# A change to a kernel

A Trainium2 kernel in raw Bass. Each change is traced through the code before it is run; then its result is given, and at the end why.

## The inputs

From the reference program:

~~~python
kernel_name = 'mk_conv_preact_d2_conv_nchw512_1294a0'
~~~

The reference program's inputs, by name, type and shape:

~~~text
x: float32 [2, 512, 64, 64]
L0_conv_ln_w: float32 [512]
L0_conv_ln_b: float32 [512]
L0_conv_in_proj_w: float32 [2048, 512]
L0_conv_conv_w: float32 [1024, 4]
L0_conv_conv_b: float32 [1024]
L0_conv_x_proj_w: float32 [64, 1024]
L0_conv_dt_proj_w: float32 [1024, 32]
L0_conv_dt_proj_b: float32 [1024]
L0_conv_A_log: float32 [1024, 16]
L0_conv_D_skip: float32 [1024]
L0_conv_out_proj_w: float32 [512, 1024]
L1_conv_m: float32 [1024, 512]
~~~

## The kernel

This version passes the check below. Parts that the changes do not touch are left out, as marked.

~~~python
from contextlib import ExitStack
import concourse.bass as bass
from concourse import mybir
F32 = mybir.dt.float32
F32R = mybir.dt.float32r
U32 = mybir.dt.uint32
ALU = mybir.AluOpType
ACT = mybir.ActivationFunctionType
AXX = mybir.AxisListType.X
P = 128
NB = 2
L = 64 * 64
T = 512
NJ = L // T
NG = NB * NJ
# ... lines 16 to 18 left out
KD = DI // P
NS = 16
RANK = 32
TAPS = 4
HIST = TAPS - 1
# ... lines 24 to 30 left out
DELTA, DU, U, Z = range(4)
# ... lines 32 to 40 left out
def split_matmul(nc, out, lhs, rhs, start, stop):
    nc.tensor.matmul(out, lhs[0], rhs[0], start=start, stop=False)
    nc.tensor.matmul(out, lhs[1], rhs[0], start=False, stop=False)
    return nc.tensor.matmul(out, lhs[0], rhs[1], start=False, stop=stop)
def group_params(nc, tag, keep, stats, scale, shift, early=()):
    n = NB * KC
# ... lines 47 to 91 left out
def setup(nc, keep, d):
    with ExitStack() as ctx:
# ... lines 94 to 114 left out
        def _(sp):
            sp.dma_start(wf[:], d.w_in).then_inc(weights, 16)
            with sp.Fori(0, NB * KC // 4) as i:
# ... lines 118 to 121 left out
        def _(pool):
# ... lines 123 to 125 left out
            for row in (0, 64):
                pool.dma_start(keep.w_dt[row:row + RANK, :], d.w_dt).then_inc(consts, 16)
                pool.dma_start(keep.w_dt[row + RANK:row + RANK + 1, :], d.b_dt).then_inc(consts, 16)
        @block.scalar
        def _(act):
# ... lines 131 to 134 left out
            for k in range(KC):
                nc.scalar.activation(keep.w_in[0][:, k, :], wf[:, k, :], ACT.Copy, scale=lnw[:, k:k + 1]).then_inc(high, 1)
# ... lines 137 to 139 left out
        def _(pe):
            pe.wait_ge(norm_w, 32)
            pe.wait_ge(weights, 16)
            for m in range(2 * KD):
                for k in range(KC):
                    last = nc.tensor.matmul(bias_ps[:, m:m + 1], wf[:, k, m * P:(m + 1) * P], lnb[:, k:k + 1],
                                            start=(k == 0), stop=(k == KC - 1))
            last.then_inc(bias_done, 1)
        @block.vector
        def _(dve):
            nc.vector.memset(keep.gn_eps[:], GN_EPS).then_inc(eps_set, 1)
            nc.vector.memset(keep.mean_w[:], 1.0 / DIM).then_inc(eps_set, 1)
            dve.sem_inc(stats_done, 4)
            dve.wait_ge(norm_w, 32)
            for k in range(KC):
                dve.wait_ge(high, k + 1)
                nc.vector.scalar_tensor_tensor(keep.w_in[1][:, k, :], wf[:, k, :], lnw[:, k:k + 1],
                                               keep.w_in[0][:, k, :].bitcast(F32), ALU.mult, ALU.subtract).then_inc(rest, 1)
            with dve.Fori(0, NB * KC // 4) as i:
                for s in range(4):
                    dve.wait_ge(x_tile[s], 16 * i + 16)
                    for j in range(NJ):
                        last = nc.vector.bn_stats(keep.stats[:, 4 * i + s, j, :], xt[:, s, j * T:(j + 1) * T])
                    last.then_inc(stats_done, 1)
            dve.wait_ge(bias_done, 1)
            nc.vector.tensor_copy(keep.b_in[:], bias_ps[:, 0:2 * KD]).then_inc(rest, 1)
            dve.wait_ge(exp_done, 1)
            nc.vector.tensor_scalar(keep.neg_a[:], alog[:], -1.0, None, ALU.mult).then_inc(rest, 1)
            dve.wait_ge(rest, KC + 2)
# ... lines 169 to 174 stand in the diff
        sd = w.sb("sd", [P, T])
        rs = w.sb("rs", [P, T])
        xn = [w.sb("xn_hi", [P, KC, T], F32R), w.sb("xn_lo", [P, KC, T], F32R)]
        xr = w.sb("xr", [P, 4, HIST + T])
        hist = w.sb("hist", [P, KD, HIST])
        u = w.sb("u", [P, KD, T])
        z = w.sb("z", [P, 4, T])
        delta = w.sb("delta", [P, KD, T])
        du = w.sb("du", [P, KD, T])
# ... lines 184 to 189 left out
        mm = w.ps("mm", [P, RING, T])
# ... lines 191 to 206 left out
        s_mm = w.sem("block_projected")
        s_xr = w.sem("xr_done")
# ... lines 209 to 212 left out
        s_u = w.sem("u_done")
        s_z = w.sem("z_done")
# ... lines 215 to 217 left out
        s_ab = w.sem("abs_done")
        s_rl = w.sem("relu_done")
# ... lines 220 to 225 left out
        s_du = w.sem("du_done")
        s_zero = w.sem("hist_zeroed")
        st_u = [w.sem(f"u_stored{i}") for i in range(2)]
        st_z = [w.sem(f"z_stored{i}") for i in range(2)]
        st_dl = [w.sem(f"delta_stored{i}") for i in range(2)]
        st_du = [w.sem(f"du_stored{i}") for i in range(2)]
# ... lines 232 to 238 stand in the diff
                with eng.Fori(0, NJ - peeled) as j:
                    main(b, j, lambda n: (b, j + n))
                for j in range(NJ - peeled, NJ):
                    main(b, j, lambda n: divmod(b * NJ + j + n, NJ) if b * NJ + j + n < NG else None)
        @block.sync
        def _(sp):
            def load(b, j, g):
                sp.wait_ge(s_xl, KC * g)
                sp.dma_start(v[:], x_view[b, j]).then_inc(s_x, 16)
            def store(g, tile, what, h, done):
                sp.dma_start(d.spill[g][:, 4 * h:4 * h + 4, what, :], tile[:, 4 * h:4 * h + 4, :]).then_inc(done[h], 16)
            def store_z(g, q):
# ... lines 251 to 281 stand in the diff
                sp.wait_ge(s, 32 * NG + 16)
            sp.wait_ge(st_bc, 32 * NG + 32)
        @block.gpsimd
        def _(pool):
            def main(b, j, after):
                g = b * NJ + j
                for m in range(KD):
                    n = KD * g + m
                    pool.wait_ge(s_r, 2 * g + m // 4 + 1)
                    pool.wait_ge(s_ln, 2 * g + m // 4 + 1)
                    nc.gpsimd.tensor_tensor(du[:, m, :], du[:, m, :], r[:, m % 4, :], ALU.subtract).then_inc(s_c1, 1)
                    pool.wait_ge(s_c1, n + 5)
                    nc.gpsimd.tensor_tensor(du[:, m, :], du[:, m, :], e[:, m, :], ALU.add).then_inc(s_c2, 1)
                    pool.wait_ge(s_rl, n + 1 + KD)
                    pool.wait_ge(s_c2, n + 1 + KD)
                    nc.gpsimd.tensor_tensor(delta[:, m, :], delta[:, m, :], du[:, m, :], ALU.add).then_inc(s_dl, 1)
                    pool.wait_ge(s_dl, n + 1)
                    nc.gpsimd.tensor_tensor(du[:, m, :], u[:, m, :], delta[:, m, :], ALU.mult).then_inc(s_du, 1)
            pool.sem_inc(s_c1, 4)
            pool.sem_inc(s_c2, KD)
            pool.sem_inc(s_du, KD)
            chunks(pool, lambda: None, main)
        @block.scalar
        def _(act):
            def norm_v(b, g):
                act.wait_ge(s_x, 16 * g + 16)
                for k in range(KC):
                    c = b * KC + k
                    last = nc.scalar.activation(v[:, k, :], v[:, k, :], ACT.Identity,
                                                bias=keep.shift[:, c:c + 1], scale=keep.scale[:, c:c + 1])
                last.then_inc(s_v, 1)
            def square(g):
                act.wait_ge(s_vc, g + 1)
                act.wait_ge(s_var, g + 1)
                nc.scalar.activation(sq[:], v[:], ACT.Square).then_inc(s_sq, 1)
            def root(g):
                act.wait_ge(s_var, g + 2)
                act.wait_ge(s_rs, g + 1)
# ... lines 320 to 328 stand in the diff
                act.wait_ge(s_cv, n + 5)
                act.wait_ge(s_du, n + 1)
                if m % 4 == 0:
# ... lines 332 to 347 stand in the diff
                nc.scalar.activation(e[:, rows, :], e[:, rows, :], ACT.Exp, scale=-1.0).then_inc(s_e, 1)
                act.wait_ge(s_e, 2 * g + h + 1)
                act.wait_ge(st_du[h], 16 * g + 16)
                nc.scalar.activation(du[:, rows, :], e[:, rows, :], ACT.Ln, bias=1.0).then_inc(s_ln, 1)
            def prologue():
                norm_v(0, 0)
# ... lines 354 to 365 stand in the diff
                    if m == 4 and after(1):
                        square(g + 1)
                    if m == 5 and after(1):
                        root(g + 1)
                silu_u(g, KD - 1)
# ... lines 371 to 381 stand in the diff
            act.sem_inc(s_z, 4)
            act.sem_inc(s_dt, 1)
            act.sem_inc(s_ab, KD)
            chunks(act, prologue, main)
        @block.tensor
        def _(pe):
            def mean(g):
                pe.wait_ge(s_pre, 2 * g + 1)
                pe.wait_ge(s_rs, g + 1)
                nc.tensor.matmul(st_ps[:], keep.mean_w[:], half[:, 0, :], start=True, stop=True).then_inc(s_mu, 1)
# ... lines 392 to 428 stand in the diff
                        var(g + 1)
                pe.wait_ge(s_dt, g + 1)
                for m in range(KD):
# ... lines 432 to 448 stand in the diff
        def _(dve):
            nc.vector.memset(ones[:], 0.0).then_inc(s_zero, 1)
            nc.vector.memset(hist[:], 0.0).then_inc(s_zero, 1)
            dve.wait_ge(s_zero, 2)
            for row in (RANK, 64 + RANK):
                nc.vector.memset(ones[row:row + 1, :], 1.0).then_inc(s_one, 1)
            dve.sem_inc(s_rs, 1)
            dve.sem_inc(s_rl, KD)
            dve.sem_inc(s_cv, 4)
            dve.sem_inc(s_out, KD)
# ... lines 459 to 464 left out
            def add_values(g):
                dve.wait_ge(s_v, g + 1)
                dve.wait_ge(s_var, g + 1)
                add_blocks(v, 2 * g)
            def add_squares(g):
                dve.wait_ge(s_sq, g + 1)
                add_blocks(sq, 2 * g + 1)
            def centre(g):
                dve.wait_ge(s_mu, g + 1)
                nc.vector.tensor_tensor(v[:], v[:], over_blocks(st_ps), ALU.subtract).then_inc(s_vc, 1)
            def invert(g):
                dve.wait_ge(s_sd, g + 1)
                nc.vector.reciprocal(rs[:], sd[:]).then_inc(s_rs, 1)
            def normalise(g):
                dve.wait_ge(s_rs, g + 2)
                nc.vector.tensor_tensor(v[:], v[:], over_blocks(rs), ALU.mult).then_inc(s_xn, 1)
# ... lines 481 to 487 stand in the diff
                    dve.wait_ge(s_xh, KC * g + k + 1)
                    nc.vector.tensor_tensor(xn[1][:, k, :], v[:, k, :], xn[0][:, k, :].bitcast(F32),
                                            ALU.subtract).then_inc(s_xl, 1)
            def conv(g, m):
                n = KD * g + m
                slot = m % 4
                dve.wait_ge(s_cv, n + 1)
                dve.wait_ge(s_out, n + 1)
                nc.vector.tensor_copy(xr[:, slot, 0:HIST], hist[:, m, :]).then_inc(s_in, 1)
                dve.wait_ge(s_xr, n + 1)
                dve.wait_ge(s_in, n + 1)
                dve.wait_ge(s_u, n + 1)
                nc.vector.tensor_scalar(acc[:, m % 2, :], xr[:, slot, 0:T], keep.conv_w[:, m, 0:1],
                                        keep.conv_b[:, m:m + 1], ALU.mult, ALU.add).then_inc(s_cs, 1)
                nc.vector.tensor_copy(hist[:, m, :], xr[:, slot, T:T + HIST]).then_inc(s_out, 1)
                for i in range(1, TAPS):
                    dve.wait_ge(s_cs, 3 * n + i)
                    last = nc.vector.scalar_tensor_tensor(acc[:, m % 2, :], xr[:, slot, i:i + T], keep.conv_w[:, m, i:i + 1],
# ... lines 506 to 516 stand in the diff
                nc.vector.tensor_scalar(r[:], e[:, 4 * h:4 * h + 4, :], 1.0, -1.0, ALU.add, ALU.add).then_inc(s_r, 1)
            def prologue():
                add_values(0)
                centre(0)
                add_squares(0)
# ... lines 522 to 553 stand in the diff
    NT = KD * NS
    NP = NT // 2
    NC = NT // 4
    PI = NS // 2
    XR = 8
# ... lines 559 to 563 left out
    for p, r in enumerate(PAST):
# ... lines 565 to 570 left out
    with ExitStack() as ctx:
# ... lines 572 to 606 left out
        def chunks(eng, body, before=None):
            for b in range(NB):
                if before:
                    before(b)
                body(b, 0, 0, [(b - 1, NJ - 1), (b - 1, NJ - 2)] if b else [], True)
                body(b, 1, 1, [(b, 0), (b - 1, NJ - 1)] if b else [(b, 0)], True)
                with eng.Fori(1, NJ // 2 - (b == NB - 1)) as jj:
                    for u in range(2):
                        j = 2 * jj + u
                        body(b, j, u, [(b, j - 1), (b, j - 2)], True)
                if b == NB - 1:
                    body(b, NJ - 2, 0, [(b, NJ - 3), (b, NJ - 4)], True)
                    body(b, NJ - 1, 1, [(b, NJ - 2), (b, NJ - 3)], False)
        @block.sync
        def _(sp):
# ... lines 622 to 643 left out
            def body(b, j, u, past, more):
                g = b * NJ + j
                for i in range(KD):
                    if i == 0 and past:
                        c_next(g - 1, 3)
                    if i == 1 and past:
                        if len(past) > 1:
                            x1_out(g - 2, 3)
                        x_in(*past[0], 1)
                    if i in (3, 5) and past:
                        x1_out(g - 1, (i - 3) // 2)
                        x_in(*past[0], (i + 1) // 2)
                    if i == 7:
                        if past:
# ... lines 658 to 662 left out
                    elif more:
# ... lines 664 to 674 left out
            for s in st_x1:
                sp.sem_inc(s, 16)
# ... lines 677 to 683 left out
            chunks(sp, body)
            x1_out(NG - 2, 3)
            x_in(NB - 1, NJ - 1, 1)
            x1_out(NG - 1, 0)
            x_in(NB - 1, NJ - 1, 2)
            x1_out(NG - 1, 1)
            x_in(NB - 1, NJ - 1, 3)
            x1_out(NG - 1, 2)
            x1_out(NG - 1, 3)
            for s in st_x1:
                sp.wait_ge(s, 32 * NG + 16)
        @block.gpsimd
        def _(pool):
            def decay_input(g, k):
# ... lines 698 to 703 left out
                du = blk[:, i % 4, DU:DU + 1, :].broadcast_to([P, 4, T])
                nc.gpsimd.tensor_tensor(dbu[:, k % 2], b_all[:, 4 * q:4 * q + 4, :], du, ALU.mult).then_inc(s_dbu, 1)
# ... lines 706 to 711 left out
            def body(b, j, u, past, more):
                g = b * NJ + j
                for k in range(NC):
                    if k < NC - 1:
                        decay_input(g, k + 1)
                    elif more:
# ... lines 718 to 722 left out
            chunks(pool, body)
        @block.scalar
        def _(act):
# ... lines 726 to 737 left out
            def body(b, j, u, past, more):
                g = b * NJ + j
                for p in range(NP):
# ... lines 741 to 743 left out
                    elif past:
                        keep_state(g - 1, PAST[p])
                    if not BY_POOL[PAST[p]] and (p >= 3 or past):
# ... lines 747 to 749 left out
                    for r in range(2):
                        c = i * NS + n + r
                        nc.scalar.activation(da[:, SLOT[p], r, :], blk[:, i % 4, DELTA, :], ACT.Exp,
                                             scale=keep.neg_a[:, c:c + 1]).then_inc(s_da, 1)
                    if p % PI == 5 and i in (2, 4, 6) and past:
                        x1_sum(g - 1, i // 2 - 1)
                    if p == 5 and len(past) > 1:
                        x1_sum(g - 2, KC - 1)
            act.sem_inc(s_st, 3)
            act.sem_inc(s_sum, 1)
            chunks(act, body)
            for p in range(3):
                keep_state(NG - 1, PAST[p])
            x1_sum(NG - 2, 3)
            for m in range(KC):
                x1_sum(NG - 1, m)
        @block.tensor
        def _(pe):
            def project(g, u, m, first, last):
                for i in range(first, last):
                    if i == 0:
                        pe.wait_ge(s_sum, KC * g + m + 1)
                    done = nc.tensor.matmul(o_ps[:], w_out[:, i, m * P:(m + 1) * P], yg[:, u, i, :],
                                            start=(i == 0), stop=False)
                if last == KD:
                    pe.wait_ge(s_x[m % 2], 32 * g + 16 * (m // 2) + 16)
                    nc.tensor.matmul(o_ps[:], keep.ident[:], x_res[:, m % 2, :], start=False, stop=True).then_inc(s_op, 1)
            def body(b, j, u, past, more):
                g = b * NJ + j
                for i in range(KD):
                    pe.wait_ge(s_blk[i % 4], 32 * g + 16 * (i // 4) + 16)
                    pe.wait_ge(s_yg, KD * g + i + 1)
                    nc.tensor.matmul(y_ps[:], skip[:, i, :], blk[:, i % 4, U, :], start=True, stop=False)
                    for p in range(PI * i, PI * i + PI):
# ... lines 784 to 787 left out
                        for r in range(2):
                            last = nc.tensor.matmul(y_ps[:], keep.ident[:], hc[:, p % XR, r, :],
                                                    start=False, stop=(p % PI == PI - 1 and r == 1))
                        last.then_inc(s_acc, 1)
                    if past:
                        project(g - 1, 1 - u, i // 2, 4 * (i % 2), 4 * (i % 2) + 4)
            pe.sem_inc(s_acc, XR)
            pe.wait_ge(s_skip, KD)
            pe.wait_ge(s_w, 16)
            chunks(pe, body)
            pe.wait_ge(s_yg, KD * NG + 1)
            for m in range(KC):
                project(NG - 1, 1, m, 0, KD)
        @block.vector
        def _(dve):
# ... lines 803 to 805 left out
            dve.sem_inc(s_h, 4)
            dve.sem_inc(s_yg, 1)
            def before(b):
# ... lines 809 to 841 left out
            def body(b, j, u, past, more):
                g = b * NJ + j
                for p in range(NP):
# ... lines 845 to 848 left out
                    i, at = divmod(p, PI)
                    if at == 2:
                        if i:
                            gate(g, u, i - 1)
                        elif past:
                            gate(g - 1, 1 - u, KD - 1)
                    if at == 6 and i in (2, 4, 6) and past:
                        statistics(*past[0], i // 2 - 1)
                    if p == 6 and len(past) > 1:
                        statistics(*past[1], KC - 1)
                weigh(g, NP - 1)
            chunks(dve, body, before)
            gate(NG - 1, 1, KD - 1)
            statistics(NB - 1, NJ - 2, KC - 1)
            for m in range(KC):
                statistics(NB - 1, NJ - 1, m)
            dve.wait_ge(s_res, KC * NG)
def memory_setup(nc, keep, d):
    with ExitStack() as ctx:
# ... lines 868 to 881 left out
        PER = T // P
        @block.scalar
        def _(act):
# ... lines 885 to 891 left out
            for n, (c, f) in enumerate(HALVES):
# ... lines 893 to 895 left out
        def _(pe):
            pe.sem_inc(s_lo, 4)
            pe.wait_ge(s_mn, KK)
            for n, (c, f) in enumerate(HALVES):
                pe.wait_ge(s_lo, n + 1)
                for i in range(PER):
                    last = nc.tensor.transpose(tr[:, n % 4, i * P:(i + 1) * P], mn[:, f * PER + i, c * P:(c + 1) * P],
                                               keep.ident[:])
                last.then_inc(s_tr, 1)
        @block.vector
        def _(dve):
# ... lines 907 to 913 left out
            for n, (c, f) in enumerate(HALVES):
                cols = slice(f * T, (f + 1) * T)
# ... lines 916 to 920 left out
def assign(nc, keep, d):
    SUMS = (0, 2, 4, 6, KK)
    TT = T // P
    with ExitStack() as ctx:
# ... lines 925 to 973 left out
        def chunks(eng, main):
            def pair(b, i, fixed):
                for u in range(2):
                    g = b * NJ + 2 * i + u
                    if fixed:
                        main(g, u, g // 2, lambda n: (g + n) // NJ if g + n < NG else None, g == 0)
                    else:
                        main(g, u, b * (NJ // 2) + i, lambda n: b, False)
            for b in range(NB):
                head = 1 if b == 0 else 0
                for i in range(head):
                    pair(b, i, True)
                with eng.Fori(head, NJ // 2 - 1) as i:
                    pair(b, i, False)
                pair(b, NJ // 2 - 1, True)
        @block.sync
        def _(sp):
            def load(g):
                sp.wait_ge(s_vl, g + 1)
                sp.wait_ge(s_vt, TT * g + TT)
                sp.dma_start(v[:], d.x1[g]).then_inc(s_x, 16)
            def store(g, u):
                sp.wait_ge(s_et, 2 * TT * g + 4 * TT)
                sp.dma_start(d.soft[g], et[:, u]).then_inc(st_e[u], 16)
            def main(g, u, i, after, first):
                if after(1) is not None:
                    load(g + 1)
                if not first:
                    store(g - 1, 1 - u)
            for u in range(2):
                sp.sem_inc(st_e[u], 16)
            chunks(sp, main)
            store(NG - 1, 1)
            for u in range(2):
                sp.wait_ge(st_e[u], 16 * NG // 2 + 16)
        @block.gpsimd
        def _(pool):
            nc.gpsimd.memset(keep.count[:], 0.0).then_inc(s_zc, 1)
            pool.wait_ge(s_zc, 1)
            def main(g, u, i, after, first):
                for s in range(TT):
                    n = TT * g + s
                    pool.wait_ge(s_oh, n + 3)
                    pool.wait_ge(s_ct, n + TT + 1)
                    nc.gpsimd.tensor_tensor(keep.count[:], keep.count[:], oh[:, u, s, :].bitcast(F32),
                                            ALU.add).then_inc(s_ct, 1)
            pool.sem_inc(s_ct, TT + 1)
            chunks(pool, main)
            pool.wait_ge(s_ct, TT * NG + TT + 1)
        @block.scalar
        def _(act):
            def norm_v(b, g):
                act.wait_ge(s_x, 16 * g + 16)
                for k in range(KC):
                    c = b * KC + k
                    last = nc.scalar.activation(v[:, k, :], v[:, k, :], ACT.Identity,
                                                bias=keep.shift[:, c:c + 1], scale=keep.scale[:, c:c + 1])
                last.then_inc(s_v, 1)
            def split(g):
                act.wait_ge(s_v, g + 1)
                act.wait_ge(s_sc, TT * g + 1)
                nc.scalar.activation(vp[0][:], v[:], ACT.Copy).then_inc(s_vh, 1)
# ... lines 1036 to 1042 left out
            def exp(g, s):
                act.wait_ge(s_nb, TT * g + s + 1)
                act.wait_ge(s_ix, TT * g + s + 1)
                act.wait_ge(s_tt, 2 * TT * g + 2 * s + 2 * TT - 2)
                nc.scalar.activation(e[:, s % 2, :], sc_ps[:, s % 2, :], ACT.Exp, bias=nb[:, s:s + 1],
                                     scale=rn[:, s:s + 1], accum_out=es[:, s:s + 1]).then_inc(s_ex, 1)
# ... lines 1049 to 1055 left out
            def main(g, u, i, after, first):
                for s in range(TT):
                    tokens(g, u, s)
                act.wait_ge(s_ss, TT * g + TT + 1)
                act.wait_ge(s_cl, g + 1)
                nc.scalar.activation(nrm[:], ss[:], ACT.Sqrt).then_inc(s_nr, 1)
                for s in range(TT):
                    if s == 0 and not first:
                        turned(g - 1, 1 - u, i, TT - 1)
                    if s == TT - 1 and after(1) is not None:
                        split(g + 1)
                    exp(g, s)
                    if s > 0:
                        turned(g, u, i, s - 1)
                    if s == 1 and after(1) is not None:
                        norm_v(after(1), g + 1)
            act.sem_inc(s_ex, 2)
            act.sem_inc(s_ss, 1)
            act.sem_inc(s_et, 2 * TT)
            norm_v(0, 0)
            split(0)
            chunks(act, main)
            turned(NG - 1, 1, 0, TT - 1)
        @block.tensor
        def _(pe):
            def turn_tokens(g, s):
# ... lines 1082 to 1085 left out
                for k in range(KC):
                    last = nc.tensor.transpose(tr_ps[:, s % 2, k * P:(k + 1) * P], v[:, k, s * P:(s + 1) * P],
                                               keep.ident[:])
                last.then_inc(s_vt, 1)
            def turn_exp(g, s, tokens_before=None):
                pe.wait_ge(s_en, TT * g + s + 1)
                for f in range(2):
                    if tokens_before is not None:
                        pe.wait_ge(s_xl, TT * tokens_before + f + 3)
                    pe.wait_ge(s_et, 2 * TT * g + 2 * s + f - 1 + 2 * TT)
                    for i in range(4):
                        k = 4 * f + i
                        last = nc.tensor.transpose(tr_ps[:, f, i * P:(i + 1) * P], e[:, s % 2, k * P:(k + 1) * P],
                                                   keep.ident[:])
                    last.then_inc(s_tt, 1)
            def sums(g, u, k):
# ... lines 1102 to 1104 left out
                for s in range(TT):
                    for part in xt:
                        last = nc.tensor.matmul(sum_ps[:, k % 2, :], oh[:, u, s, k * P:(k + 1) * P], part[:, u, s, :],
                                                start=(s == 0 and part is xt[0]), stop=(s == TT - 1 and part is xt[1]))
                last.then_inc(s_sp, 1)
            def main(g, u, i, after, first):
                pe.wait_ge(s_v, g + 1)
                turn_tokens(g, 0)
                turn_tokens(g, 1)
                pe.wait_ge(s_vh, g + 1)
                pe.wait_ge(s_vl, g + 2)
                for s in range(TT):
                    n = TT * g + s
                    pe.wait_ge(s_ex, n + 1)
                    pe.wait_ge(s_oh, n + 1)
                    for f in range(KM // T):
                        cols = slice(f * T, (f + 1) * T)
                        for k in range(KC):
                            last = split_matmul(nc, sc_ps[:, s % 2, cols], [t[:, k, s * P:(s + 1) * P] for t in vp],
                                                [t[:, k, cols] for t in keep.mt], k == 0, k == KC - 1)
                    last.then_inc(s_sc, 1)
                    if s == 0:
                        turn_tokens(g, 2)
                        turn_tokens(g, 3)
                    for k in range(SUMS[s], SUMS[s + 1]):
                        if not first:
                            sums(g - 1, 1 - u, k)
                    if s > 0:
                        turn_exp(g, s - 1, g if s == 1 else None)
                    elif not first:
                        turn_exp(g - 1, TT - 1, g)
            pe.sem_inc(s_vt, TT)
            pe.sem_inc(s_tt, 2 * TT)
            pe.sem_inc(s_sc, 1)
            pe.sem_inc(s_sp, 2 * KK)
            chunks(pe, main)
            for k in range(KK):
                sums(NG - 1, 1, k)
                if k == 0:
                    turn_exp(NG - 1, TT - 1)
        @block.vector
        def _(dve):
            nc.vector.memset(keep.sums[:], 0.0).then_inc(s_zs, 1)
            dve.wait_ge(s_zs, 1)
            dve.sem_inc(s_oh, 2)
            dve.sem_inc(s_ad, 2)
            dve.sem_inc(s_vl, 1)
            dve.sem_inc(s_cl, 1)
            def split(g):
                dve.wait_ge(s_vh, g + 1)
                nc.vector.tensor_tensor(vp[1][:], v[:], vp[0][:].bitcast(F32), ALU.subtract).then_inc(s_vl, 1)
# ... lines 1156 to 1192 left out
            def main(g, u, i, after, first):
                for s in range(TT):
                    tokens(g, u, s)
                for s in range(TT):
                    if s:
                        softmax(g, s - 1)
                    nearest(g, u, s)
                    if s == TT - 1 and after(1) is not None:
                        split(g + 1)
                    for k in range(SUMS[s], SUMS[s + 1]):
                        if not first:
                            add(g - 1, k)
                softmax(g, TT - 1)
            split(0)
            chunks(dve, main)
            for k in range(KK):
                add(NG - 1, k)
            dve.wait_ge(s_ad, KK * NG + 2)
def readout(nc, keep, d):
    with ExitStack() as ctx:
# ... lines 1213 to 1235 left out
        def chunks(eng, body):
            with eng.Fori(0, NG // 2) as i:
                for u in range(2):
                    body(2 * i + u, u, i)
        @block.gpsimd
        def _(pool):
# ... lines 1242 to 1246 left out
            chunks(pool, body)
        @block.sync
        def _(sp):
            for u in range(2):
                sp.sem_inc(s_st[u], 16)
            for b in range(NB):
                with sp.Fori(0, NJ // 2) as i:
# ... lines 1254 to 1257 left out
            for u in range(2):
                sp.wait_ge(s_st[u], 16 * NG // 2 + 16)
        @block.scalar
        def _(act):
# ... lines 1262 to 1268 left out
            chunks(act, body)
        @block.tensor
        def _(pe):
            pe.sem_inc(s_o, 2 * KC)
            pe.wait_ge(s_one, 1)
            for k in range(KK):
                last = nc.tensor.matmul(o_ps[:, 0, 0, k:k + 1], keep.count[:, k * P:(k + 1) * P], ones[:],
                                        start=True, stop=True)
            last.then_inc(s_cnt, 1)
            pe.wait_ge(s_nl, KK)
            def body(g, u, i):
                pe.wait_ge(s_eh, g + 1)
                pe.wait_ge(s_el, g + 3)
                for m in range(KC):
                    pe.wait_ge(s_r, KC * g + m + 1)
                    for k in range(KK):
                        last = split_matmul(nc, o_ps[:, u, m, :], [t[:, k, m * P:(m + 1) * P] for t in nm],
                                            [t[:, u, k, :] for t in ep], k == 0, k == KK - 1)
                    last.then_inc(s_o, 1)
            chunks(pe, body)
        @block.vector
        def _(dve):
            dve.sem_inc(s_r, 2 * KC)
            dve.sem_inc(s_el, 2)
# ... lines 1293 to 1308 left out
            def split(g, u):
                dve.wait_ge(s_eh, g + 1)
                nc.vector.tensor_tensor(ep[1][:, u], et[:, u], ep[0][:, u].bitcast(F32), ALU.subtract).then_inc(s_el, 1)
# ... lines 1312 to 1316 left out
            split(0, 0)
            with dve.Fori(0, NG // 2 - 1) as i:
                for u in range(2):
                    split(2 * i + u + 1, 1 - u)
                    residual(2 * i + u, u, i)
            split(NG - 1, 1)
            residual(NG - 2, 0, NG // 2 - 1)
            residual(NG - 1, 1, NG // 2 - 1)
class Names:
    pass
def program(nc, d):
    d.spill = nc.dram_tensor("spill", (NG, P, KD, 4, T), F32).ap()
    d.bc = nc.dram_tensor("bc", (NG, 2 * NS, T), F32).ap()
    d.x1 = nc.dram_tensor("x1", (NG, P, KC, T), F32).ap()
    d.soft = nc.dram_tensor("soft", (NG, P, KK, T), F32).ap()
    keep = Names()
    with ExitStack() as all_phases:
        w = Place(nc, all_phases, "keep")
        keep.ident = w.sb("ident", [P, P])
        keep.gavg = w.sb("gavg", [P, P])
        keep.gn_eps = w.sb("gn_eps", [P, 1])
        keep.stats = w.sb("stats", [P, NB * KC, NJ, 6])
        keep.scale = w.sb("scale", [P, NB * KC])
        keep.shift = w.sb("shift", [P, NB * KC])
        with ExitStack() as mamba:
# ... lines 1342 to 1344 left out
            with ExitStack() as first:
                w = Place(nc, first, "l0f")
                keep.w_in = [w.sb("w_in_hi", [P, KC, 2 * DI], F32R), w.sb("w_in_lo", [P, KC, 2 * DI], F32R)]
# ... lines 1348 to 1352 left out
                keep.w_dt = w.sb("w_dt", [P, DI])
# ... lines 1354 to 1364 left out
            keep.count = w.sb("count", [P, KM])
# ... lines 1366 to 1380 left out
def kernel(**inputs):
# ... lines 1382 to 1385 left out
    rows = lambda t: t.reshape(-1, P, *t.shape[1:]).swapaxes(0, 1)
    channel = np.arange(P)
    x_dbl = np.zeros((P, DI), np.float32)
    for row, first, count in ((0, 0, RANK), (64, 0, RANK), (40, RANK, NS), (104, RANK + NS, NS)):
# ... lines 1390 to 1419 left out
~~~

## The check

Each version is built for the chip and then run in the instruction-level simulator with its race detector on. The run must end, and the outputs must be finite and agree with the reference within bounds. A version can fail by a data race, a semaphore race, a deadlock, NaN or inf, wrong values, a read of memory that it has not written, or a refusal by the build. The simulator fills memory that was never written with NaN and refuses most reads of bytes that still belong to an earlier tile. The race detector takes semaphore waits and drains, with what follows from them, as order. Queue order serves between TensorE's matmuls and transposes, except in the row-tile case below; on another engine it does not order a compute instruction's write after an earlier compute instruction's read, whatever the distance. It also counts as data races, when nothing orders them, two engines on one PSUM bank and 32-partition quadrant, reads included; two matmuls from different row tiles of one tiling mode into one bank and quadrant; and two Pool instructions in which different Q7 cores both read or both write the same 16 partitions, the cores being counted from each operand's start partition. A wait on an engine's compute instruction covers its earlier compute instructions. Most reads of SBUF or PSUM bytes last written under another tensor's name are refused, padding included.

## Change 1, to the kernel above

~~~diff
--- before.py
+++ after.py
@@ -169,6 +169,11 @@
             dve.wait_ge(eps_set, 2)
 def front(nc, keep, d):
     RING = 4
+    ORDER = [("x", 0)] + [("d", m) for m in range(4)] + [("z", 0)] + [("d", m) for m in range(4, KD)]
+    ORDER += [(what, m) for m in range(1, KD) for what in "xz"]
+    AT = {what: i for i, what in enumerate(ORDER)}
+    def count(g, kind, m):
+        return len(ORDER) * (g + 1 if kind == "d" else g) + AT[kind, m] + 1
     with ExitStack() as ctx:
         w = Place(nc, ctx, "fr")
         v = keep.v
@@ -232,7 +237,6 @@
         st_bc = w.sem("bc_stored")
         block = ctx.enter_context(nc.Block())
         x_view = d.x.rearrange("b (k p) (j r) w -> b j p k (r w)", p=P, j=NJ)
-        NQ = 3 * KD
         def chunks(eng, prologue, main, peeled=1):
             prologue()
             for b in range(NB):
@@ -251,31 +255,44 @@
                 sp.wait_ge(s_z, KD * g + 2 * q + 2 + 4)
                 i = q % 2
                 sp.dma_start(d.spill[g][:, 2 * q:2 * q + 2, Z, :], z[:, 2 * i:2 * i + 2, :]).then_inc(st_z[i], 16)
-            def prologue():
-                load(0, 1, 1)
-            def main(b, j, after):
-                g = b * NJ + j
-                store_z(g, 0)
-                store_z(g, 1)
-                sp.wait_ge(s_u, KD * g + 4 + 2)
-                store(g, u, U, 0, st_u)
-                store_z(g, 2)
-                store_z(g, 3)
-                sp.wait_ge(s_u, KD * g + KD + 2)
-                store(g, u, U, 1, st_u)
+            def store_bc(g):
                 sp.wait_ge(s_dt, g + 2)
                 sp.dma_start(d.bc[g][0:NS, :], dt[40:40 + NS, :]).then_inc(st_bc, 16)
                 sp.dma_start(d.bc[g][NS:2 * NS, :], dt[104:104 + NS, :]).then_inc(st_bc, 16)
-                if after(2):
-                    load(*after(2), g + 2)
-                for h in range(2):
-                    sp.wait_ge(s_du, KD * g + 4 * h + 4 + KD)
-                    store(g, du, DU, h, st_du)
-                    store(g, delta, DELTA, h, st_dl)
+            def store_delta(g, h):
+                sp.wait_ge(s_du, KD * g + 4 * h + 4 + KD)
+                store(g, du, DU, h, st_du)
+                store(g, delta, DELTA, h, st_dl)
+            def store_u(g, h):
+                sp.wait_ge(s_u, KD * g + 4 * h + 4 + 2)
+                store(g, u, U, h, st_u)
+            def main(b, j, after, first=False):
+                g = b * NJ + j
+                if not first:
+                    store_bc(g - 1)
+                if after(1):
+                    load(*after(1), g + 1)
+                store_z(g, 0)
+                store_z(g, 1)
+                if not first:
+                    store_delta(g - 1, 0)
+                store_u(g, 0)
+                store_z(g, 2)
+                store_z(g, 3)
+                if not first:
+                    store_delta(g - 1, 1)
+                store_u(g, 1)
             for s in st_u + st_z + st_dl + st_du:
                 sp.sem_inc(s, 16)
             sp.sem_inc(st_bc, 32)
-            chunks(sp, prologue, main, 2)
+            main(0, 0, lambda n: (0, n), True)
+            for b in range(NB):
+                with sp.Fori(1 - b, NJ - 1) as j:
+                    main(b, j, lambda n: (b, j + n))
+                main(b, NJ - 1, lambda n: (b + n, 0) if b + n < NB else None)
+            store_bc(NG - 1)
+            store_delta(NG - 1, 0)
+            store_delta(NG - 1, 1)
             for s in st_u + st_dl + st_du:
                 sp.wait_ge(s, 16 * NG + 16)
             for s in st_z:
@@ -320,9 +337,9 @@
                 nc.scalar.activation(sd[:], st_ps[:], ACT.Sqrt, bias=keep.gn_eps[:, 0:1]).then_inc(s_sd, 1)
             def keep_x(g, m):
                 n = KD * g + m
-                act.wait_ge(s_mm, NQ * g + 2 * m + 1)
+                act.wait_ge(s_mm, count(g, "x", m))
                 act.wait_ge(s_cv, n + 1)
-                nc.scalar.activation(xr[:, m % 4, HIST:], mm[:, 2 * m % RING, :], ACT.Identity,
+                nc.scalar.activation(xr[:, m % 4, HIST:], mm[:, AT["x", m] % RING, :], ACT.Identity,
                                      bias=keep.b_in[:, m:m + 1]).then_inc(s_xr, 1)
             def silu_u(g, m):
                 n = KD * g + m
@@ -332,16 +349,16 @@
                     act.wait_ge(st_u[m // 4], 16 * g + 16)
                 nc.scalar.activation(u[:, m, :], acc[:, m % 2, :], ACT.Silu).then_inc(s_u, 1)
             def silu_z(g, m):
-                act.wait_ge(s_mm, NQ * g + 2 * m + 2)
+                act.wait_ge(s_mm, count(g, "z", m))
                 if m % 2 == 0:
                     act.wait_ge(st_z[m // 2 % 2], 32 * g + 16 * (m // 4) + 16)
-                nc.scalar.activation(z[:, m % 4, :], mm[:, (2 * m + 1) % RING, :], ACT.Silu,
+                nc.scalar.activation(z[:, m % 4, :], mm[:, AT["z", m] % RING, :], ACT.Silu,
                                      bias=keep.b_in[:, KD + m:KD + m + 1]).then_inc(s_z, 1)
             def absolute(g, m):
                 n = KD * g + m
-                act.wait_ge(s_mm, NQ * g + 2 * KD + m + 1)
+                act.wait_ge(s_mm, count(g, "d", m))
                 act.wait_ge(s_c2, n + 1)
-                nc.scalar.activation(e[:, m, :], mm[:, m % RING, :], ACT.Abs).then_inc(s_ab, 1)
+                nc.scalar.activation(e[:, m, :], mm[:, AT["d", m] % RING, :], ACT.Abs).then_inc(s_ab, 1)
             def exp_log(g, h):
                 rows = slice(4 * h, 4 * h + 4)
                 act.wait_ge(s_ab, KD * g + KD + 4 * h + 4)
@@ -354,12 +371,12 @@
                 square(0)
                 root(0)
                 keep_x(0, 0)
+                silu_z(0, 0)
             def main(b, j, after):
                 g = b * NJ + j
-                for m in range(KD):
-                    if m:
-                        keep_x(g, m)
-                        silu_u(g, m - 1)
+                for m in range(1, KD):
+                    keep_x(g, m)
+                    silu_u(g, m - 1)
                     silu_z(g, m)
                     if m == 1 and after(1):
                         norm_v(after(1)[0], g + 1)
@@ -371,11 +388,16 @@
                 act.wait_ge(s_xd, g + 1)
                 act.wait_ge(st_bc, 32 * g + 32)
                 nc.scalar.activation(dt[:], xd_ps[:], ACT.Identity, bias=ones[:, 0:1]).then_inc(s_dt, 1)
-                for m in range(KD):
-                    absolute(g, m)
-                exp_log(g, 0)
                 if after(1):
                     keep_x(g + 1, 0)
+                for m in range(4):
+                    absolute(g, m)
+                if after(1):
+                    silu_z(g + 1, 0)
+                for m in range(4, KD):
+                    absolute(g, m)
+                nc.scalar.preload_act_table_set("natural_log_exp_and_others")
+                exp_log(g, 0)
                 exp_log(g, 1)
             act.wait_ge(s_one, 2)
             act.sem_inc(s_u, 2)
@@ -392,37 +414,45 @@
             def var(g):
                 pe.wait_ge(s_pre, 2 * g + 2)
                 nc.tensor.matmul(st_ps[:], keep.mean_w[:], half[:, 0, :], start=True, stop=True).then_inc(s_var, 1)
-            def after_x(g, m):
-                pe.wait_ge(s_xr, KD * g + m + 1)
-            def after_z(g, m):
-                pe.wait_ge(s_z, KD * g + m + 1 + 4)
-            def after_dt(g, m):
-                pe.wait_ge(s_ab, KD * g + KD + m + 1)
-                pe.wait_ge(s_rl, KD * g + KD + m + 1)
-            def project(g, q, col):
+            def bank_free(g, kind, m):
+                past, n = ORDER[AT[kind, m] - RING]
+                chunk = g + (kind == "d") - (AT[kind, m] < RING) - (past == "d")
+                if past == "x":
+                    pe.wait_ge(s_xr, KD * chunk + n + 1)
+                elif past == "z":
+                    pe.wait_ge(s_z, KD * chunk + n + 1 + 4)
+                else:
+                    pe.wait_ge(s_ab, KD * chunk + KD + n + 1)
+                    pe.wait_ge(s_rl, KD * chunk + KD + n + 1)
+            def project(g, kind, m, first=False):
+                col = (m if kind == "x" else KD + m) * P
+                if not first:
+                    bank_free(g, kind, m)
                 for k in range(KC):
-                    if q == 0:
+                    if (kind, m) == ("x", 0):
                         pe.wait_ge(s_xh, KC * g + k + 1)
                         pe.wait_ge(s_xl, KC * g + k + 1)
-                    last = split_matmul(nc, mm[:, q % RING, :], [part[:, k, col:col + P] for part in keep.w_in],
+                    last = split_matmul(nc, mm[:, AT[kind, m] % RING, :], [part[:, k, col:col + P] for part in keep.w_in],
                                         [part[:, k, :] for part in xn], k == 0, k == KC - 1)
                 last.then_inc(s_mm, 1)
+            def project_dt(g, first, last):
+                for m in range(first, last):
+                    bank_free(g, "d", m)
+                    row = 64 * (m % 2)
+                    nc.tensor.matmul(mm[:, AT["d", m] % RING, :], keep.w_dt[row:row + RANK + 1, m * P:(m + 1) * P],
+                                     dt[row:row + RANK + 1, :], start=True, stop=True).then_inc(s_mm, 1)
             def prologue():
                 mean(0)
                 var(0)
+                pe.sem_inc(s_mm, 4)
+                project(0, "x", 0, True)
+                project(0, "z", 0, True)
+                pe.sem_inc(s_mm, 4)
             def main(b, j, after):
                 g = b * NJ + j
-                for m in range(KD):
-                    if m < 2:
-                        after_dt(g - 1, 4 + 2 * m)
-                    else:
-                        after_x(g, m - 2)
-                    project(g, 2 * m, m * P)
-                    if m < 2:
-                        after_dt(g - 1, 5 + 2 * m)
-                    else:
-                        after_z(g, m - 2)
-                    project(g, 2 * m + 1, (KD + m) * P)
+                for m in range(1, KD):
+                    project(g, "x", m)
+                    project(g, "z", m)
                     if m == 3 and after(1):
                         mean(g + 1)
                     if m == 5 and after(1):
@@ -432,17 +462,13 @@
                     pe.wait_ge(s_u, KD * g + m + 1 + 2)
                     last = nc.tensor.matmul(xd_ps[:], keep.w_xp[:, m, :], u[:, m, :], start=(m == 0), stop=(m == KD - 1))
                 last.then_inc(s_xd, 1)
+                if after(1):
+                    project(g + 1, "x", 0)
                 pe.wait_ge(s_dt, g + 2)
-                for m in range(KD):
-                    if m >= 4:
-                        after_dt(g, m - 4)
-                    elif m % 2 == 0:
-                        after_x(g, 6 + m // 2)
-                    else:
-                        after_z(g, 6 + m // 2)
-                    row = 64 * (m % 2)
-                    nc.tensor.matmul(mm[:, m % RING, :], keep.w_dt[row:row + RANK + 1, m * P:(m + 1) * P],
-                                     dt[row:row + RANK + 1, :], start=True, stop=True).then_inc(s_mm, 1)
+                project_dt(g, 0, 4)
+                if after(1):
+                    project(g + 1, "z", 0)
+                project_dt(g, 4, KD)
             pe.sem_inc(s_var, 1)
             chunks(pe, prologue, main)
         @block.vector
@@ -481,7 +507,7 @@
             def split(g, before=None):
                 dve.wait_ge(s_xn, g + 1)
                 if before is not None:
-                    dve.wait_ge(s_mm, NQ * before + 2 * KD)
+                    dve.wait_ge(s_mm, count(before, "z", KD - 1))
                 for k in range(KC):
                     nc.vector.tensor_copy(xn[0][:, k, :], v[:, k, :]).then_inc(s_xh, 1)
                 for k in range(KC):
@@ -506,11 +532,11 @@
                                                           acc[:, m % 2, :], ALU.mult, ALU.add)
                     last.then_inc(s_cs if i < TAPS - 1 else s_cv, 1)
             def positive(g, m):
-                dve.wait_ge(s_mm, NQ * g + 2 * KD + m + 1)
+                dve.wait_ge(s_mm, count(g, "d", m))
                 dve.wait_ge(s_ab, KD * g + KD + m + 1)
                 if m % 4 == 0:
                     dve.wait_ge(st_dl[m // 4], 16 * g + 16)
-                nc.vector.tensor_scalar(delta[:, m, :], mm[:, m % RING, :], 0.0, None, ALU.max).then_inc(s_rl, 1)
+                nc.vector.tensor_scalar(delta[:, m, :], mm[:, AT["d", m] % RING, :], 0.0, None, ALU.max).then_inc(s_rl, 1)
             def rounded(g, h):
                 dve.wait_ge(s_e, 2 * g + h + 1)
                 dve.wait_ge(s_c1, KD * g + 4 * h + 4)
@@ -522,32 +548,39 @@
                 invert(0)
                 normalise(0)
                 split(0)
-                conv(0, 0)
+                for m in range(4):
+                    conv(0, m)
             def main(b, j, after):
                 g = b * NJ + j
-                for m in range(1, KD):
-                    conv(g, m)
-                    if m == 2 and after(1):
-                        add_values(g + 1)
-                    if m == 3 and after(1):
-                        centre(g + 1)
-                    if m == 4 and after(1):
-                        add_squares(g + 1)
-                    if m == 5 and after(1):
-                        invert(g + 1)
-                    if m == 6 and after(1):
-                        normalise(g + 1)
                 if after(1):
-                    split(g + 1, g)
-                for m in range(KD):
-                    positive(g, m)
+                    add_values(g + 1)
+                    centre(g + 1)
+                conv(g, 4)
+                if after(1):
+                    add_squares(g + 1)
+                conv(g, 5)
+                if after(1):
+                    invert(g + 1)
+                conv(g, 6)
+                if after(1):
+                    normalise(g + 1)
+                conv(g, 7)
                 if after(1) is None or after(1)[0] != b:
                     dve.wait_ge(s_out, KD * g + KD + KD)
                     nc.vector.memset(hist[:], 0.0).then_inc(s_zero, 1)
                     dve.wait_ge(s_zero, b + 3)
+                if after(1):
+                    split(g + 1, g)
+                for m in range(4):
+                    positive(g, m)
+                if after(1):
+                    conv(g + 1, 0)
+                for m in range(4, KD):
+                    positive(g, m)
                 rounded(g, 0)
                 if after(1):
-                    conv(g + 1, 0)
+                    for m in range(1, 4):
+                        conv(g + 1, m)
                 rounded(g, 1)
             chunks(dve, prologue, main)
 def scan(nc, keep, d):
~~~

### Trace

1. The hunks in order.
 - `ORDER`, `AT` and `count` define one sequence of 24 projections over the `mm` ring and the value `s_mm` must reach for each.
 - `NQ` goes away.
 - The sync queue: `prologue` goes; `store_bc` and `store_delta` move one chunk later, with `load` of chunk g+1 placed early. It touches `st_bc`, `st_du`, `st_dl`, `st_u`.
 - `keep_x`, `silu_z`, `absolute`: waits on `s_mm` and bank indices come from `count` and `AT`.
 - ACT prologue gains `silu_z(0, 0)`. ACT main takes `keep_x(g + 1, 0)` and `silu_z(g + 1, 0)` in among `absolute`, plus a table preload.
 - TensorE: `bank_free`, `project`, `project_dt`, a prologue with two `pe.sem_inc(s_mm, 4)`, and a reordered main.
 - VectorE: `split`, `positive` use `count`; prologue runs four `conv`; main is reordered.

2. The sequence by hand. `ORDER` gives x0 at 0, d0..d3 at 1..4, z0 at 5, d4..d7 at 6..9, x1 at 10, z1 at 11, up to x7 at 22 and z7 at 23. Its length is 24, equal to the old 3*KD. `count(0,"x",0)` = 1, `count(0,"z",0)` = 6, `count(0,"x",1)` = 11, `count(0,"z",7)` = 24. For d, `count(0,"d",0)` = 24 + 1 + 1 = 26 and `count(1,"x",0)` = 25. In TensorE main of chunk 0, the tail issues x0 of chunk 1 (25), d0..d3 (26..29), z0 (30), d4..d7 (31..34). The numbering of a steady chunk agrees with the issue order.

3. Banks. RING is 4, so x0 has bank 0, d0..d3 banks 1,2,3,0, z0 bank 1, d4..d7 banks 2,3,0,1, x1 bank 2, z1 bank 3. `bank_free(0,"x",1)` takes `ORDER[6]`, d4, with chunk = 0 + 0 - 0 - 1 = -1, and waits `s_ab` for 8*(-1)+8+4+1 = 5; ACT's `sem_inc(s_ab, KD)` supplies 8. `bank_free(0,"d",3)` takes `ORDER[0]`, x0, with chunk 0+1 = 1, so `s_xr` >= 9, which is `keep_x(1, 0)`. That activation is issued before `absolute` in ACT main. For `bank_free(1,"x",0)`, `ORDER[-4]` is x6 (AT 20), chunk = 1 + 0 - 1 - 0 = 0, `s_xr` >= 7. The ring reuse closes.

4. The TensorE prologue needs the same numbering for the first chunk, where no d exists. The lines are:
 `pe.sem_inc(s_mm, 4)`, `project(0, "x", 0, True)`, `project(0, "z", 0, True)`, `pe.sem_inc(s_mm, 4)`.
 The values reached are 4, then 5 after x0, 6 after z0, and 10 after the last. The end value 10 agrees with `count(0,"x",1)` = 11. But x0 is meant to be the increment from 0 to 1, and here it is the increment from 4 to 5. The four placeholder counts for d0..d3 stand in front of x0 though `ORDER` places them after it. Who waits for 1?

5. The reader is `keep_x(0, 0)` in the ACT prologue: `act.wait_ge(s_mm, count(g, "x", m))`, that is `s_mm` >= 1. The placeholder raises `s_mm` to 4 as soon as the TensorE sequencer passes `var(0)`. So this wait no longer follows the x0 matmuls. The second wait, `act.wait_ge(s_cv, n + 1)`, asks for 1 and VectorE's `dve.sem_inc(s_cv, 4)` meets it at the start. No other wait stands in `keep_x`.

6. Can ACT really arrive early? Its prologue runs `norm_v`, `square(0)`, `root(0)`, `keep_x(0, 0)`. `root(0)` waits `s_var` >= 2, met by the `var(0)` matmul, and writes `sd`. Next on the ACT queue is `keep_x(0, 0)`. On TensorE, x0 first waits `s_xh` >= 1 and `s_xl` >= 1. Those come from `split(0)`, which waits `s_xn`, from `normalise(0)`, which waits `s_rs` >= 2, from `invert(0)`, which waits `s_sd` >= 1, which is `root(0)` itself. So between `root(0)` and the first x0 matmul lie a reciprocal, a full multiply, and the split copies and subtractions over KC blocks on VectorE. `keep_x(0, 0)` needs only a semaphore already at 4. It reads `mm[:, 0, :]` while nothing has written that bank in this phase.

7. What bytes does it find? `mm` is allocated fresh in `front`, and only `project` and `project_dt` write it in the printed lines. TensorE issues none of them before x0. The bank holds either the NaN fill or whatever the previous phase's PSUM tensors, such as `bias_ps`, left under another name. Both are refused reads.

8. A further consequence: the x0 matmul later writes bank 0 with no order after ACT's read, since the chain in step 6 passes through `root(0)`, which precedes `keep_x`. The page on PSUM in the Trainium skill states that nothing arbitrates such an access; as a report it is a data race, and it comes at the matmul, after the read.

9. The second placeholder is also weak. `pe.sem_inc(s_mm, 4)` after z0 is a sequencer instruction. The Trainium skill's page on PSUM says the sequencer waits only for dispatch of earlier engine instructions, not their completion. `silu_z(0, 0)` waits for 6, and 4 + 4 = 8 can meet it before z0 completes. That is a wait which different increments can meet, again later in time than step 5.

10. Remaining places, briefly. Sync: `main(0, 0, lambda n: (0, n), True)` issues `load(0, 1, 1)`, as the removed prologue did, and the final `store_bc(NG - 1)` and two `store_delta` calls drain chunk NG-1. VectorE's prologue `conv(0, 1..3)` needs x1..x3 from TensorE main, which needs only `s_xr`, `s_z` and initial credits there; ACT's `silu_u` waits on those convs in turn, with no cycle. `split(g + 1, g)` waits 24(g+1), and z7 of chunk g is the last reader of `xn`. `preload_act_table_set` takes a set name that the Trainium skill lists as holding exp and ln; its builder check is unseen.

11. Weighing. The early `keep_x(0, 0)` is very likely met in the run, though nothing orders it, because x0 cannot start until VectorE has worked through a chain that begins at the instruction right before the read. The read of unwritten (or other-named) PSUM comes first; the data race on bank 0 and the semaphore race on `s_mm` follow. The forecast is a refused read in the front phase, with a race report the nearest alternative.

Verdict before the run: it reads memory that it has not written, or goes out of bounds (chance of passing: 4 in 100).

### Result

The version read memory that it had not written, or went out of bounds.

~~~text
RuntimeError: Attempt to read data for psum tensor fr_mm (id: 3) accessed memory that's potentially conflicting with
  - su_bias_ps (line 38, 
~~~

## Trying a fix

Steps 5 and 7 found it: `fr_mm` (id 3) is read over `su_bias_ps` bytes (line 38; the message is cut there). Placeholders must follow their reads, which also protects banks 0 and 1 from x2 and z2. The last chunk needs stand-ins for its missing x0 and z0.

~~~diff
--- before.py
+++ after.py
@@ -391,8 +391,12 @@
                 if after(1):
                     keep_x(g + 1, 0)
+                else:
+                    act.sem_inc(s_xr, 1)
                 for m in range(4):
                     absolute(g, m)
                 if after(1):
                     silu_z(g + 1, 0)
+                else:
+                    act.sem_inc(s_z, 1)
                 for m in range(4, KD):
                     absolute(g, m)
@@ -445,7 +449,9 @@
                 mean(0)
                 var(0)
+                project(0, "x", 0, True)
+                pe.wait_ge(s_xr, 1)
                 pe.sem_inc(s_mm, 4)
-                project(0, "x", 0, True)
                 project(0, "z", 0, True)
+                pe.wait_ge(s_z, 5)
                 pe.sem_inc(s_mm, 4)
             def main(b, j, after):
@@ -465,8 +471,15 @@
                 if after(1):
                     project(g + 1, "x", 0)
+                else:
+                    bank_free(g + 1, "x", 0)
+                    pe.sem_inc(s_mm, 1)
                 pe.wait_ge(s_dt, g + 2)
                 project_dt(g, 0, 4)
                 if after(1):
                     project(g + 1, "z", 0)
+                else:
+                    bank_free(g + 1, "z", 0)
+                    pe.wait_ge(s_mm, count(g, "d", 3))
+                    pe.sem_inc(s_mm, 1)
                 project_dt(g, 4, KD)
             pe.sem_inc(s_var, 1)
~~~

`keep_x(0, 0)` now needs the x0 increment, and `silu_z(0, 0)` the z0 increment. In the last chunk `count` and `bank_free` expect x0 and z0 of chunk NG; the four stand-ins supply `s_mm`, `s_xr` and `s_z`, where a deadlock was hidden. The waits for d0 and d3 keep bank 1 and the counts ordered. The new increments follow the reads or increments that earlier waits counted. The remaining risk is a race on left-out lines. Chance of passing: 87 in 100.

The patched version gave wrong values.

~~~text
output 0 (2, 512, 64, 64): relative error 1.082e-01 (under 2e-2 is asked for); farthest at (0, 389, 29, 4): -234.6017608642578 for -995.8829956054688
~~~

### A second try, on top of the first

The first fault is gone: the run ends with no refused read or deadlock, and another fault shows. Output 0 has relative error 1.082e-01, where under 2e-2 is asked for; its farthest element is -234.60 for -995.88. Recounted, `ORDER`, `count`, `AT` and `bank_free` give every reader its own projection, and each reused tile waits for its last reader. The one added line that can alter an operand's result without altering order is `preload_act_table_set("natural_log_exp_and_others")`. It fixes the table for `Exp` and `Ln`, while `Silu` follows in the next chunk. Likely that choice makes an activation inexact or wrong, and the nearest-centre choice in `assign` can amplify a small error. The repair leaves table placement to the build, as in the passing version.

~~~diff
--- before.py
+++ after.py
@@ -401,5 +401,4 @@
                 for m in range(4, KD):
                     absolute(g, m)
-                nc.scalar.preload_act_table_set("natural_log_exp_and_others")
                 exp_log(g, 0)
                 exp_log(g, 1)
~~~

Without the explicit choice, `Abs`, `Exp`, `Ln` and `Silu` get their tables as in the version that passed, and the reordered projections stay. No semaphore count or space total changes. The cause is reached by exclusion: how the simulator treats a preloaded set is not printed, so wrong values could remain if a left-out line depends on the order of the chunks. Chance of passing: 66 in 100.

The patched version passed the check.

With the preload line gone the values agree, so that line brought the error; how it did so stays a guess. The patch cures the faults and gives up the chosen table set. One wait is stricter than needed: TensorE waits for `keep_x(0, 0)` before z0, though for bank 0 waiting before x2 would do. "Placeholders must follow their reads": following the completed increment of the matmuls, as by a wait on `s_mm`, would satisfy the counts; only the banks need the reads. Not run on a chip.

## Why change 1 failed

The first rule is the check's: most reads of SBUF or PSUM bytes last written under another tensor's name are refused. Before the change, the removed `NQ * g + 2 * m + 1` made the first wait ask for 1, and only the x0 matmuls' own increment could supply it.

The second fault is a wait for an increment that nobody issues: in the last chunk `count` and `bank_free` number an x0 and z0 that `after(1)` leaves out. The removed `after_x(g, 6 + m // 2)` asked only for work of the same chunk.

The third showed as wrong values with all waits met. On a chip, an activation whose function is missing from the active table set gives a wrong result and no fault; whether the simulator's error came about in this way is not shown. No preload stands in the printed lines before the change; the run bears out that the explicit preload disturbed the result, but not which activation it hit.

A chip would be harmed by the early read too (not run): PSUM keeps old data, so ACT would take stale values for x0.

The trace in hindsight. The forecast of the first failure was right; steps 4 to 6 decided it: 4 before x0, a wait for 1, and x0 behind `root(0)`.

Step 3 is false: "The ring reuse closes."
- First chunk: x2 (position 12, bank 0) asks only for d6's credit, though x0 is the bank's last real writer; z2 has the same gap after z0. The patched version adds `pe.wait_ge(s_xr, 1)` and `pe.wait_ge(s_z, 5)`.
- Last chunk: d3 waits for `s_xr` >= 8*16 + 1 = 129, while `keep_x` reaches 128. That is a hang (not run), as `s_mm` stopping two short would be; the `else` branches remove both.

Steps 8 and 9 name the bank 0 race and the `s_mm` race; the patched version has neither. Step 10 left open only the preload's builder check. The build accepted the line, and the question to ask was what it does to values: the first try failed on them, and the second, which differs in that line alone, passed.

Step 6 says slightly too much: the first x0 matmul waits for `s_xl` >= 1, so only the first of the KC subtractions has to precede it; the read is early all the same.

To carry over. When a change renumbers a shared counter over a reordered sequence, recount the first and last trips: for each wait that does not count a placeholder increment, order that increment after the wait or after the increments that the wait counts, and find the real last user of each bank where ring entries are absent. Judge an added table preload by its effect on values too, since no wait shows it.
